# A change to a kernel

A Trainium2 kernel in raw Bass. Each change is traced through the code before it is run; then its result is given, and at the end why.

## The inputs

From the reference program:

~~~python
kernel_name = 'mk_xattn_ffn_d4_seqx_r4_2f8135'
~~~

The reference program's inputs, by name, type and shape:

~~~text
x: float32 [8, 112, 512]
ctx_2048: float32 [8, 375, 512]
mask_BxSx4224_bf0: bool [8, 112, 1056]
L0_xattn_wq: float32 [512, 512]
L0_xattn_wk: float32 [512, 512]
L0_xattn_wv: float32 [512, 512]
L0_xattn_wo: float32 [512, 512]
L0_ffn_w_gate: float32 [2048, 512]
L0_ffn_w_up: float32 [2048, 512]
L0_ffn_w_down: float32 [512, 2048]
L1_xattn_wq: float32 [512, 2048]
L1_xattn_wk: float32 [512, 512]
L1_xattn_wv: float32 [512, 512]
L1_xattn_wo: float32 [2048, 512]
L1_xattn_wk_ctx: float32 [512, 512]
L1_xattn_wv_ctx: float32 [512, 512]
L1_xattn_q_norm_w: float32 [128]
L1_xattn_k_norm_w: float32 [128]
L1_ffn_w_gate: float32 [2048, 512]
L1_ffn_w_up: float32 [2048, 512]
L1_ffn_w_down: float32 [512, 2048]
L2_xattn_Wq: float32 [512, 512]
L2_xattn_Wg: float32 [512, 512]
L2_xattn_bg: float32 [512]
L2_xattn_Wkv: float32 [1024, 512]
L2_xattn_Wo: float32 [512, 512]
L2_ffn_weight: float32 [512, 512]
L2_ffn_bias: float32 [512]
L3_xattn_wq: float32 [512, 512]
L3_xattn_bq: float32 [512]
L3_xattn_wkv: float32 [1024, 512]
L3_xattn_bkv: float32 [1024]
L3_xattn_wp: float32 [512, 512]
L3_xattn_bp: float32 [512]
L3_ffn_gate_cp: float32 [8134]
L3_ffn_up_cp: float32 [8134]
L3_ffn_down_cp: float32 [8134]
~~~

## The kernel

This version passes the check below. Parts that the changes do not touch are left out, as marked.

~~~python
from contextlib import ExitStack
import concourse.bass as bass
from concourse import mybir
F32 = mybir.dt.float32
BF16 = mybir.dt.bfloat16
ALU = mybir.AluOpType
ACT = mybir.ActivationFunctionType
AX = mybir.AxisListType.X
RADD = bass.bass_isa.ReduceOp.add
P = 128
NB, T, D = 8, 112, 512
S, SP, NS = 375, 125, 3
KT = D // P
SK = S + T
F = 2048
FT, FC = F // P, F // 512
HD, NH, NG = 128, 16, 4
HW = 32
# ... lines 19 to 22 left out
KEYS = [(0, SP), (SP, SP), (2 * SP, SP), (S, T)]
class Ring:
    def __init__(self, filled, drained, banks, order):
        self.sem_filled, self.sem_drained = filled, drained
        slot = {n: banks[j % len(banks)][0] for j, (n, _) in enumerate(order)}
        self.bank = {n: banks[j % len(banks)][1] for j, (n, _) in enumerate(order)}
        self.count, self.before, last = {}, {}, {}
        for i in range(NB + max(lag for _, lag in order)):
            for n, lag in order:
                if 0 <= i - lag < NB:
                    self.before[i - lag, n] = last.get(slot[n])
                    self.count[i - lag, n] = last[slot[n]] = len(self.count) + 1
    def wait_filled(self, eng, b, n):
        eng.wait_ge(self.sem_filled, self.count[b, n])
    def wait_drained(self, eng, b, n):
        eng.wait_ge(self.sem_drained, self.count[b, n])
    def wait_free(self, eng, b, n):
        if self.before[b, n] is not None:
            eng.wait_ge(self.sem_drained, self.before[b, n])
class Chain:
    def __init__(self, sem):
        self.eng, self.sem, self.n = None, sem, 0
# ... lines 45 to 51 left out
class Area:
    def __init__(self, region, at=0):
        self.region, self.at = region, at
    def get(self, n, /, rows=P, dt=F32, **dims):
        words = n if dt is F32 else (n + 1) // 2
        assert self.at + words <= self.region.shape[1], (self.at + words, self.region.shape)
        v = self.region[0:rows, self.at:self.at + words]
        self.at += words
        if dt is not F32:
            v = v.bitcast(dt)
        if dims:
            names = " ".join(dims)
            v = v.rearrange(f"p ({names}) -> p {names}", **dims)
        return v
def transposes(pe, pieces, idn):
    for dst, src in pieces:
        k = src.shape[0]
        ins = pe.transpose(dst, src, idn[0:k, 0:k])
    return ins
def product(pe, dst, pairs):
    for k, (lhs, rhs) in enumerate(pairs):
        ins = pe.matmul(dst, lhs, rhs, start=k == 0, stop=k == len(pairs) - 1)
    return ins
def build(nc, io, out, upto=8):
    with ExitStack() as ctx:
        def sb(name, shape, dt=F32):
            return ctx.enter_context(nc.sbuf_tensor(name, shape, dt))
        def dram(name, shape, dt=F32):
            return nc.dram_tensor(name, shape, dt, kind="Internal").ap()
        sems = {}
        def sem(name):
# ... lines 83 to 89 stand in the diff
        WK = sb("WK", [P, 11264])
        small = sb("small", [P, 3200 // 4])
        xr = X[0:T, :].rearrange("p (b d) -> p b d", b=NB)
        sm = Area(small)
        ident = sm.get(P)
        identb = sm.get(P, dt=BF16)
        ones = sm.get(P)
        neghalf = sm.get(4)
        knw = sm.get(1)
        bk3 = sm.get(KT)
        headmask = sm.get(4)
        wsum = sm.get(32, m=8, c=4)
        wtot = sm.get(16, m=8, c=2)
# ... lines 103 to 107 left out
        tok = sm.get(64)
        blockmask = sm.get(P)
        d_k1 = dram("d_k1", [P, NB, NG * S])
        d_v1 = dram("d_v1", [SP, NB, NS * D])
        d_kv2 = dram("d_kv2", [P, NB, KT * 132])
        d_k3 = dram("d_k3", [P, NB, KT * S])
        d_v3 = dram("d_v3", [SP, NB, NS * D])
# ... lines 115 to 119 left out
        def rings(stage, a_banks, a_order, d_banks, d_order, o_banks=None, o_order=None):
            def ring(tag, banks, order):
                return Ring(sem(f"{stage}_{tag}_filled"), sem(f"{stage}_{tag}_drained"),
                            [(i, bank[i]) for i in banks], order)
            rs = [ring("act", a_banks, a_order), ring("dve", d_banks, d_order)]
            if o_order:
                rs.append(ring("out", o_banks, o_order))
            return rs
# ... lines 128 to 130 left out
        dve_chain, pool_chain = Chain(sem("dve_step")), Chain(sem("pool_step"))
# ... lines 132 to 156 left out
        def add_to_x(dve, ring, b, scale=None):
            ring.wait_filled(dve, b, "y")
            y = ring.bank["y"][0:T, :]
            if scale is None:
                ins = dve.tensor_tensor(xr[:, b, :], y, xr[:, b, :], ALU.add)
            else:
                ins = dve.scalar_tensor_tensor(xr[:, b, :], y, scale, xr[:, b, :], ALU.mult, ALU.add)
            ins.then_inc(ring.sem_drained, 1)
# ... lines 165 to 181 left out
        def context_part():
# ... lines 183 to 199 left out
            a_order, d_order, steps = [], [], []
# ... lines 201 to 236 left out
            def store(sp, b):
                for ring, g, name, dst, src in (
# ... lines 239 to 243 left out
                    ring.wait_drained(sp, b, g)
                    sp.dma_start(dst, src.rearrange("p a e -> p (a e)")).then_inc(sem(name), 16)
            def pe(pe):
                for b in range(NB):
                    pe.wait_ge(sem(f"context_ctxT{b % 2}"), 16 * (b // 2 + 1))
                    for name in steps:
# ... lines 250 to 255 left out
                        ring = dve_ring if kind in ("k2", "v3", "kv") else act_ring
                        dst = ring.bank[name]
                        if kind in ("k1", "v1", "k2", "v2", "v3"):
                            w = dict(k1=wk1, v1=wv1, k2=wkv2[:, :, 0:D], v2=wkv2[:, :, D:2 * D],
                                     v3=wkv3[:, :, D:2 * D])[kind]
                            ring.wait_free(pe, b, name)
                            ins = product(pe, dst[0:SP, :], [(ctxT[:, b % 2, kt, j * SP:(j + 1) * SP], w[:, kt, :])
                                                             for kt in range(KT)])
                        elif kind == "T":
                            pe.wait_ge(sem("context_kn"), NS * b + j + 1)
                            ring.wait_free(pe, b, name)
                            ins = transposes(pe, [(dst[:, g * SP:(g + 1) * SP], kn[:, g * P:(g + 1) * P])
                                                  for g in range(NG)], ident)
                        elif kind == "k3":
                            ring.wait_free(pe, b, name)
                            ins = product(pe, dst[:, 0:S], [(wkv3[:, kt, j * P:(j + 1) * P], ctxT[:, b % 2, kt, :])
                                                            for kt in range(KT)])
                        else:
# ... lines 274 to 276 left out
                            ring.wait_free(pe, b, name)
# ... lines 278 to 283 left out
                        ins.then_inc(ring.sem_filled, 1)
            def act(act):
                act.wait_ge(sem("context_small"), 16 * 7)
                act.copy(identb, ident).then_inc(sem("context_identb"), 1)
                for b in range(NB):
                    for name, _ in a_order:
# ... lines 290 to 314 left out
                        ins.then_inc(act_ring.sem_drained, 1)
                        if kind == "v2":
# ... lines 317 to 320 left out
                            act.activation(ex, low, ACT.Exp).then_inc(sem("context_exp"), 1)
# ... lines 322 to 329 left out
            def dve(dve):
                link = dve_chain.on(dve)
                dve.wait_ge(sem("context_small"), 16 * 7)
                for b in range(NB):
                    for s in range(NS):
# ... lines 335 to 350 left out
                        dve.scalar_tensor_tensor(fk[:, s, :], k2, 0.0, ex, ALU.max, ALU.add
                                                 ).then_inc(dve_ring.sem_drained, 1)
# ... lines 353 to 355 left out
                        dve.tensor_tensor(v3o[:, s, :], dve_ring.bank[f"v3_{s}"][0:SP, :], bv3, ALU.add
                                          ).then_inc(dve_ring.sem_drained, 1)
                    for a in range(2):
# ... lines 359 to 366 left out
                        ins.then_inc(dve_ring.sem_drained, 1)
                    if b < 6:
                        dve.wait_ge(sem("context_abs"), b + 1)
                        dve.tensor_reduce(wtot[:, b, 0:1], wsum[:, b, :], AX, ALU.add).then_inc(sem("context_sum"), 1)
# ... lines 371 to 416 left out
        def weights_part():
# ... lines 418 to 490 left out
            def act(act):
# ... lines 492 to 495 left out
                def ways(i):
                    if i >= 2:
                        act.wait_ge(sem("spline_w_ready"), last_group(i - 2) + 1)
                    for j in range(4):
                        ins = act.activation(u[:, i % 2, 0, j * P:(j + 1) * P], way, ACT.Relu,
                                             bias=knot[:, i // 16, 4 * (i % 16) + j:4 * (i % 16) + j + 1])
# ... lines 502 to 584 left out
        def attention0(stage, n):
# ... lines 586 to 590 left out
            qT, kT = A.get(KT * T, kt=KT, t=T), A.get(KT * T, kt=KT, t=T)
# ... lines 592 to 594 left out
            prob = A.get(SK, rows=T)
            probT = A.get(4 * T, i=4, t=T)
            o = A.get(D, rows=T)
            oT = A.get(KT * T, kt=KT, t=T)
            nmax, total, inv = tok[0:T, 0:1], tok[0:T, 2:4], tok[0:T, 4:5]
            scale = float(D) ** -0.5
# ... lines 601 to 675 left out
            def act(act):
# ... lines 677 to 681 left out
                for b0, b1, b2 in iterations(3):
# ... lines 683 to 687 left out
                    if b1 is not None:
# ... lines 689 to 691 left out
                        act.activation(prob, act_ring.bank["s"][0:T, 0:SK], ACT.Exp, bias=nmax, scale=scale,
                                       accum_out=total[:, b1 % 2:b1 % 2 + 1]).then_inc(act_ring.sem_drained, 1)
# ... lines 694 to 733 left out
        def ternary_ffn(stage, n, m0, qb, silu, hadamard):
# ... lines 735 to 739 left out
            xi = A.get(D, rows=T, dt=BF16)
            xiT = A.get(KT * T, dt=BF16, kt=KT, t=T)
# ... lines 742 to 752 left out
            amax, cx, rx = tok[0:T, 0:2], tok[0:T, 2:6], tok[0:T, 6:7]
# ... lines 754 to 759 left out
            both = [g for c in range(FC) for g in ([gates[c], hT_g[c]] if hadamard else [gates[c], hiTs[c]])]
# ... lines 761 to 948 left out
        def attention1(stage, n):
            wq = Area(R1).get(WF, kt=KT, f=F)
            kT = Area(R1, 8192).get(NG * SK, g=NG, k=SK)
# ... lines 952 to 960 left out
            qT = A.get(2 * 4 * T, s=2, h=4, t=T)
            ctxV = A.get(NS * D, rows=SP, n=NS, e=D)
            vnew = A.get(D, rows=T)
            prob = A.get(3 * SK, rows=T, s=3, k=SK)
            probT = A.get(2 * 4 * T, s=2, i=4, t=T)
            o = A.get(D, rows=T)
            oT = A.get(FT * T, ft=FT, t=T)
# ... lines 968 to 973 left out
            nmax = tok[0:T, 20:23]
            total = tok[0:T, 24:32].rearrange("p (s h) -> p s h", s=2)
            inv = tok[0:T, 32:36]
            mx = tok[0:T, 36:39]
# ... lines 978 to 989 left out
            steps = [("kn", 0), ("vn", 0), ("q", 0), ("y", 0), ("kT", 0), ("qT", 0)] + sum(heads, [])
# ... lines 991 to 997 left out
            act_order, pt_order, out_order = [], [], []
            for kind, j in steps:
                lag = lag_of.get(kind, 1)
# ... lines 1001 to 1008 left out
            act_ring, pt_ring, out_ring = rings(stage, range(4), act_order, range(4, 6), pt_order,
# ... lines 1010 to 1054 left out
                            pe.wait_ge(sem(f"{stage}_rotated"), 5 * b + (1 if kind == "kT" else 2 + j))
# ... lines 1056 to 1103 left out
            def act(act):
                x_ready(act, n)
                for i in range(NB + 2):
                    for kind, j in steps:
# ... lines 1108 to 1121 left out
                        elif kind == "s":
                            act.wait_ge(sem(f"{stage}_max"), NH * b + j + 1)
                            act.activation(prob[:, j % 3, :], src[0:T, 0:SK], ACT.Exp, bias=nmax[:, j % 3:j % 3 + 1],
                                           scale=rq[:, (j // 4) % 2, j % 4:j % 4 + 1],
                                           accum_out=total[:, (j // 4) % 2, j % 4:j % 4 + 1]
                                           ).then_inc(act_ring.sem_drained, 1)
                        else:
                            dst = dict(kT=kT[:, :, S:SK], qT=qT[:, j % 2], oT=oT[:, 4 * j:4 * j + 4, :], xnT=xnT)[kind]
                            act.copy(dst, src[:, 0:4 * T].rearrange("p (h t) -> p h t", h=4)
                                     ).then_inc(act_ring.sem_drained, 1)
            def dve(dve):
# ... lines 1133 to 1147 left out
                def rotate(b, name, k, c, s):
                    act_ring.wait_drained(dve, b, name)
                    dve.tensor_reduce(ss, four(sq), AX, ALU.add).then_inc(sem(f"{stage}_squares"), 1)
# ... lines 1151 to 1164 left out
                for i in range(NB + 2):
                    for kind, j in steps:
# ... lines 1167 to 1173 left out
                        elif kind == "s":
# ... lines 1175 to 1177 left out
                            dve.tensor_tensor(nmax[:, j % 3:j % 3 + 1], m, rq[:, (j // 4) % 2, j % 4:j % 4 + 1],
                                              ALU.mult).then_inc(sem(f"{stage}_max"), 1)
                        elif kind == "pT":
                            pt_ring.wait_filled(dve, b, f"pT{j}")
# ... lines 1182 to 1184 left out
                            dve.tensor_copy(probT[0:T, j % 2, NS, :], src[0:T, NS * T:4 * T]
                                            ).then_inc(pt_ring.sem_drained, 1)
                        elif kind == "o" and j % 4 == 3:
# ... lines 1188 to 1190 left out
                            out_ring.wait_filled(dve, b, f"o{g}")
                            if 4 * b + g:
                                k = 4 * b + g - 1
                                act_ring.wait_filled(dve, k // 4, f"oT{k % 4}")
                            dve.tensor_tensor(four(o), out_ring.bank[f"o{g}"][0:T, :].rearrange("p (h e) -> p h e", h=4),
                                              inv.unsqueeze(2).to_broadcast([T, 4, P]), ALU.mult
                                              ).then_inc(out_ring.sem_drained, 1)
# ... lines 1198 to 1221 left out
        def attention2(stage, n):
# ... lines 1223 to 1235 left out
            oT = A.get(KT * T, kt=KT, t=T)
# ... lines 1237 to 1252 left out
            def pe(pe):
                x_ready(pe, n)
                pe.wait_ge(sem(f"{stage}_weights"), 48)
                for b0, b1, b2, b3 in iterations(4):
# ... lines 1257 to 1261 left out
                    if b2 is not None:
                        dve_ring.wait_drained(pe, b2, "q")
                        act_ring.wait_free(pe, b2, "fqT")
                        transposes(pe, [(act_ring.bank["fqT"][:, kt * T:(kt + 1) * T], fq[:, kt * P:(kt + 1) * P])
                                        for kt in range(KT)], ident).then_inc(act_ring.sem_filled, 1)
# ... lines 1267 to 1279 left out
                    if b3 is not None:
                        pe.wait_ge(sem(f"{stage}_o"), b3 + 1)
                        act_ring.wait_free(pe, b3, "oT")
                        transposes(pe, [(act_ring.bank["oT"][:, kt * T:(kt + 1) * T], o[:, kt * P:(kt + 1) * P])
                                        for kt in range(KT)], ident).then_inc(act_ring.sem_filled, 1)
                    if b0 is not None:
                        pe.wait_ge(sem(f"{stage}_xn"), b0 + 1)
                        act_ring.wait_free(pe, b0, "xnT")
                        transposes(pe, [(act_ring.bank["xnT"][:, kt * T:(kt + 1) * T], xn[:, kt * P:(kt + 1) * P])
                                        for kt in range(KT)], ident).then_inc(act_ring.sem_filled, 1)
                    if b3 is not None:
                        act_ring.wait_drained(pe, b3, "oT")
# ... lines 1292 to 1294 left out
            def act(act):
                x_ready(act, n)
                def drain(b, g, dst):
                    act_ring.wait_filled(act, b, g)
                    act.copy(dst, act_ring.bank[g][:, 0:KT * T].rearrange("p (m t) -> p m t", m=KT)
                             ).then_inc(act_ring.sem_drained, 1)
                for b0, b1, b2, b3 in iterations(4):
                    if b1 is not None:
                        act.wait_ge(sem(f"{stage}_low"), b1 + 1)
                        act.activation(ex, low, ACT.Exp).then_inc(sem(f"{stage}_exp"), 1)
                    if b2 is not None:
                        drain(b2, "fqT", fqT)
                    if b1 is not None:
# ... lines 1308 to 1310 left out
                        act.activation(gate[:, b1 % 2, :], gl, ACT.Tanh, scale=0.5).then_inc(sem(f"{stage}_gate"), 1)
                    if b3 is not None:
                        drain(b3, "oT", oT)
                    if b0 is not None:
                        drain(b0, "xnT", xnT)
            def dve(dve):
# ... lines 1317 to 1320 left out
                for b0, b1, b2, b3 in iterations(4):
# ... lines 1322 to 1331 left out
                    if b1 is not None:
# ... lines 1333 to 1335 left out
                        dve.scalar_tensor_tensor(fq, q, 0.0, ex, ALU.max, ALU.add).then_inc(dve_ring.sem_drained, 1)
# ... lines 1337 to 1339 left out
                        dve.tensor_tensor(gl, dve_ring.bank["g"][0:T, :], bg, ALU.add
                                          ).then_inc(dve_ring.sem_drained, 1)
                    if b2 is not None:
                        for a in range(2):
                            dve_ring.wait_filled(dve, b2, f"a{a}")
                            both = dve_ring.bank[f"a{a}"][0:T, 0:264].rearrange("p (c e) -> p c e", c=2)
# ... lines 1346 to 1348 left out
                            if a == 0:
                                if b2:
                                    act_ring.wait_filled(dve, b2 - 1, "oT")
                            for c in range(2):
                                ins = dve.tensor_tensor(
                                    o[:, (2 * a + c) * P:(2 * a + c + 1) * P].rearrange("p (h e) -> p h e", h=4),
                                    both[:, c, 0:P].rearrange("p (h e) -> p h e", h=4),
                                    za[:, c, :].unsqueeze(2).to_broadcast([T, 4, HW]), ALU.mult)
                            ins.then_inc(dve_ring.sem_drained, 1)
# ... lines 1358 to 1369 left out
        def ternary_layer(stage, n):
            w = Area(R1, 6144).get(KT * D, kt=KT, e=D)
            A = Area(WK)
            xn = A.get(D, rows=T)
            xnT = A.get(2 * KT * T, s=2, kt=KT, t=T)
            bias = A.get(D, rows=T)
            t = A.get(D, rows=T)
            act_ring, dve_ring = rings(stage, range(4), [("xnT", 0)], range(4, 8), [("y", 1)])
            updates.append(dve_ring)
            def load(sp):
                sp.dma_start(w.rearrange("p a b -> p (a b)"), d_w2).then_inc(sem(f"{stage}_weights"), 16)
            def sync(sp):
                x_ready(sp, n)
                sp.dma_start(bias, io.bias2.to_broadcast([T, D])).then_inc(sem(f"{stage}_bias"), 16)
            def pe(pe):
                x_ready(pe, n)
                pe.wait_ge(sem(f"{stage}_weights"), 16)
                for b0, b1 in iterations(2):
                    if b0 is not None:
                        pe.wait_ge(sem(f"{stage}_xn"), b0 + 1)
                        act_ring.wait_free(pe, b0, "xnT")
                        transposes(pe, [(act_ring.bank["xnT"][:, kt * T:(kt + 1) * T], xn[:, kt * P:(kt + 1) * P])
                                        for kt in range(KT)], ident).then_inc(act_ring.sem_filled, 1)
                    if b1 is not None:
                        act_ring.wait_drained(pe, b1, "xnT")
                        dve_ring.wait_free(pe, b1, "y")
                        product(pe, dve_ring.bank["y"][0:T, :], [(xnT[:, b1 % 2, kt, :], w[:, kt, :]) for kt in range(KT)]
                                ).then_inc(dve_ring.sem_filled, 1)
            def act(act):
                x_ready(act, n)
                for b in range(NB):
# ... lines 1401 to 1403 left out
                    act.copy(xnT[:, b % 2], act_ring.bank["xnT"][:, 0:KT * T].rearrange("p (m t) -> p m t", m=KT)
                             ).then_inc(act_ring.sem_drained, 1)
            def dve(dve):
# ... lines 1407 to 1410 left out
                for b0, b1 in iterations(2):
# ... lines 1412 to 1414 left out
                        ln_apply(dve, n, b0, xn).then_inc(sem(f"{stage}_xn"), 1)
                        if b0 + 1 < NB:
                            ln_stats(dve, link, n, b0 + 1)
                    if b1 is not None:
                        link(dve.tensor_tensor(xr[:, b1, :], xr[:, b1, :], bias, ALU.add))
                        add_to_x(dve, dve_ring, b1, ws[0:T, 6:7])
            def pool(pool):
                x_ready(pool, n)
                link = pool_chain.on(pool)
                for b in range(NB):
                    ln_power(pool, link, n, b)
            return dict(load=load, sync=sync, pe=pe, act=act, dve=dve, pool=pool)
        def attention3(stage, n):
# ... lines 1428 to 1472 stand in the diff
                    sp.dma_start(w.rearrange("p a b -> p (a b)"), d_wi[i]).then_inc(sem(f"{stage}_weights"), 16)
                    sp.dma_start(s, d_ws[i]).then_inc(sem(f"{stage}_weights"), 16)
            def sync(sp, load_next):
                x_ready(sp, n)
                sp.dma_start(bq, io.bq3.to_broadcast([T, D])).then_inc(sem(f"{stage}_bias"), 16)
# ... lines 1478 to 1488 stand in the diff
                        load_next(sp, b - 1)
            def pe(pe):
                x_ready(pe, n)
                pe.wait_ge(sem(f"{stage}_weights"), 64)
                for i in range(NB + 2):
                    for kind, j, lag in steps:
# ... lines 1495 to 1544 stand in the diff
            def act(act):
                x_ready(act, n)
# ... lines 1547 to 1571 stand in the diff
                ln_stats(dve, link, n, 0)
                dve.wait_ge(sem(f"{stage}_bias"), 32)
                def scale_of(v, c):
                    link(dve.tensor_reduce(am, v, AX, ALU.max, apply_absolute_value=True))
                    link(dve.tensor_scalar(c, am, 1.0 / 127.0, 1e-8, ALU.mult, ALU.max))
                    link(dve.reciprocal(rr, c))
                    link(dve.tensor_scalar(v, v, rr, MAGIC, ALU.mult, ALU.add))
                for i in range(NB + 2):
                    for kind, j, lag in steps:
                        b = i - lag
                        if not 0 <= b < NB:
                            continue
                        if kind == "q":
                            out_ring.wait_filled(dve, b, "q")
                            link(dve.scalar_tensor_tensor(yb, out_ring.bank["q"][0:T, :], cx[:, b % 2:b % 2 + 1], sq,
# ... lines 1587 to 1612 stand in the diff
                            scale_of(xn, cx[:, b % 2:b % 2 + 1])
# ... lines 1614 to 1620 stand in the diff
                                ln_stats(dve, link, n, b + 1)
                        elif kind == "y":
                            out_ring.wait_filled(dve, b, "y")
                            link(dve.tensor_tensor(xr[:, b, :], xr[:, b, :], bp, ALU.add))
                            link(dve.scalar_tensor_tensor(yb, out_ring.bank["y"][0:T, :], co[:, b % 2:b % 2 + 1], sp_,
                                                          ALU.mult, ALU.mult))
                            dve.tensor_tensor(xr[:, b, :], xr[:, b, :], yb, ALU.add).then_inc(out_ring.sem_drained, 1)
            def pool(pool):
                x_ready(pool, n)
                link = pool_chain.on(pool)
                for b in range(NB):
                    ln_power(pool, link, n, b)
            return dict(load=load, sync=sync, pe=pe, act=act, dve=dve, pool=pool)
        def spline_ffn(stage, n):
            W = Area(R0)
            wg, wu = (W.get(WF, kt=KT, f=F) for _ in range(2))
            wd = W.get(WF, ft=FT, e=D)
            A = Area(WK)
# ... lines 1639 to 1645 left out
            act_ring, dve_ring = rings(stage, range(4), order + [("xnT", 0)],
                                       range(4, 8), [(f"u{c}", 1) for c in range(FC)] + [("y", 2)])
            updates.append(dve_ring)
# ... lines 1649 to 1651 left out
            def pe(pe):
                x_ready(pe, n)
                pe.wait_ge(sem(f"{stage}_weights"), 48)
                for b0, b1, b2 in iterations(3):
                    for c in range(FC):
                        if b1 is not None:
                            act_ring.wait_drained(pe, b1, "xnT")
                            for w, ring, g in ((wg, act_ring, f"g{c}"), (wu, dve_ring, f"u{c}")):
                                ring.wait_free(pe, b1, g)
                                product(pe, ring.bank[g][0:T, :],
                                        [(xnT[:, kt, :], w[:, kt, c * 512:(c + 1) * 512]) for kt in range(KT)]
                                        ).then_inc(ring.sem_filled, 1)
                        if b2 is not None:
                            dve_ring.wait_drained(pe, b2, f"u{FC - 1}")
                            act_ring.wait_free(pe, b2, f"h{c}")
                            transposes(pe, [(act_ring.bank[f"h{c}"][:, j * T:(j + 1) * T],
                                             h[:, (4 * c + j) * P:(4 * c + j + 1) * P]) for j in range(4)], ident
                                       ).then_inc(act_ring.sem_filled, 1)
                    if b0 is not None:
                        pe.wait_ge(sem(f"{stage}_xn"), b0 + 1)
                        act_ring.wait_free(pe, b0, "xnT")
                        transposes(pe, [(act_ring.bank["xnT"][:, kt * T:(kt + 1) * T], xn[:, kt * P:(kt + 1) * P])
                                        for kt in range(KT)], ident).then_inc(act_ring.sem_filled, 1)
                    if b2 is not None:
                        act_ring.wait_drained(pe, b2, f"h{FC - 1}")
                        dve_ring.wait_free(pe, b2, "y")
                        product(pe, dve_ring.bank["y"][0:T, :], [(hT[:, ft, :], wd[:, ft, :]) for ft in range(FT)]
                                ).then_inc(dve_ring.sem_filled, 1)
            def act(act):
                x_ready(act, n)
                def drain(b, g, dst):
                    act_ring.wait_filled(act, b, g)
                    act.copy(dst, act_ring.bank[g][:, 0:4 * T].rearrange("p (j t) -> p j t", j=4)
                             ).then_inc(act_ring.sem_drained, 1)
                for b0, b1, b2 in iterations(3):
                    for c in range(FC):
                        if b1 is not None:
# ... lines 1689 to 1694 left out
                            act.activation(th[:, c % 2, :], src, ACT.Tanh, scale=0.5
                                           ).then_inc(act_ring.sem_drained, 1)
# ... lines 1697 to 1700 left out
            def dve(dve):
# ... lines 1702 to 1704 left out
                for b0, b1, b2 in iterations(3):
# ... lines 1706 to 1711 left out
                    if b1 is not None:
                        for c in range(FC):
# ... lines 1714 to 1720 left out
                            dve.tensor_tensor(piece, dve_ring.bank[f"u{c}"][0:T, :], piece, ALU.mult
                                              ).then_inc(dve_ring.sem_drained, 1)
# ... lines 1723 to 1822 left out
def kernel(**inputs):
# ... lines 1824 to 1845 left out
    a = dict(
# ... lines 1847 to 1862 left out
        ident=np.eye(P, dtype=f32), ones=np.ones((P, P), f32),
        blockmask=(head[:, None] == head[None, :]).astype(f32),
        headmask=(head[:, None] == np.arange(4)[None, :]).astype(f32),
# ... lines 1866 to 1875 left out
~~~

## The check

Each version is built for the chip and then run in the instruction-level simulator with its race detector on. The run must end, and the outputs must be finite and agree with the reference within bounds. A version can fail by a data race, a semaphore race, a deadlock, NaN or inf, wrong values, a read of memory that it has not written, or a refusal by the build. The simulator fills memory that was never written with NaN and refuses most reads of bytes that still belong to an earlier tile.

## Change 1, to the kernel above

~~~diff
--- before.py
+++ after.py
@@ -83,7 +83,8 @@
             if name not in sems:
                 sems[name] = ctx.enter_context(nc.semaphore(name))
             return sems[name]
-        bank = [ctx.enter_context(nc.psum_tensor(f"bank{i}", [P, 512], F32)) for i in range(8)]
+        psum = ctx.enter_context(nc.psum_tensor("psum", [P, 8 * 512], F32))
+        bank = [psum[:, i * 512:(i + 1) * 512] for i in range(8)]
         X = sb("X", [P, NB * D])
         R0 = sb("R0", [P, 24576])
         R1 = sb("R1", [P, 12288])
@@ -1428,45 +1429,49 @@
             W = Area(R1, 8192)
             wq, wp = (W.get(KT * D, dt=BF16, kt=KT, e=D) for _ in range(2))
             sq, sp_ = W.get(D, rows=T), W.get(D, rows=T)
+            V = [Area(R1, a * NS * D).get(NS * D, rows=SP, n=NS, e=D) for a in range(2)]
+            qm = Area(R1, 2 * NS * D).get(2 * NH * T, s=2, c=KT, j=4, t=T)
             A = Area(WK)
             xn = A.get(D, rows=T)
             xi = A.get(D, rows=T, dt=BF16)
             xiT = A.get(KT * T, dt=BF16, kt=KT, t=T)
             kT = A.get(2 * KT * S, s=2, kt=KT, k=S)
-            V = [Area(R1, a * NS * D).get(NS * D, rows=SP, n=NS, e=D) for a in range(2)]
             q = A.get(D, rows=T)
-            qT = A.get(2 * KT * T, s=2, kt=KT, t=T)
-            prob = A.get(3 * S, rows=T, s=3, k=S)
-            probT = A.get(2 * NS * T, rows=SP, s=2, i=NS, t=T)
+            prob = A.get(6 * S, rows=T, s=3, j=2, k=S)
+            probT = A.get(4 * NS * T, rows=SP, s=2, j=2, i=NS, t=T)
+            oT = A.get(KT * T, c=KT, t=T)
             o = A.get(D, rows=T)
             oi = A.get(D, rows=T, dt=BF16)
             oiT = A.get(KT * T, dt=BF16, kt=KT, t=T)
             bq, bp, yb = A.get(D, rows=T), A.get(D, rows=T), A.get(D, rows=T)
             scale = float(HW) ** -0.5
-            nmax = tok[0:T, 0:3]
-            total = tok[0:T, 4:20], tok[0:T, 48:64]
-            inv = tok[0:T, 20:36]
-            mx, am, rr = tok[0:T, 44:47], tok[0:T, 37:38], tok[0:T, 38:39]
-            cx, co = tok[0:T, 40:42], tok[0:T, 42:44]
+            nmax = tok[0:T, 0:6].rearrange("p (s j) -> p s j", s=3)
+            mx = tok[0:T, 6:8]
+            total = tok[0:T, 8:24], tok[0:T, 24:40]
+            inv = tok[0:T, 40:56]
+            am, rr = tok[0:T, 56:57], tok[0:T, 57:58]
+            cx, co = tok[0:T, 58:60], tok[0:T, 60:62]
+            NPAIR = NH // 2
             steps = []
-            for h in range(NH):
-                steps.append(("s", h, 1))
-                steps.append(("pT", h - 2, 1) if h >= 2 else ("pT", NH + h - 2, 2))
-                steps.append(("o", h - 3, 1) if h >= 3 else ("o", NH + h - 3, 2))
-                steps += {4: [("oi", 0, 2)], 6: [("oiT", 0, 2), ("norm", 0, 0)], 7: [("xi", 0, 0)], 8: [("y", 0, 2)],
-                          10: [("xiT", 0, 0)], 11: [("q", 0, 0)], 13: [("qT", 0, 0)]}.get(h, [])
-            act_order, pt_order, out_order = [], [], []
+            for p in range(NPAIR):
+                steps.append(("s", p, 1))
+                if p == 3:
+                    steps.append(("ot", 0, 2))
+                steps.append(("pT", p - 2, 1) if p >= 2 else ("pT", NPAIR + p - 2, 2))
+                steps.append(("o", p - 3, 1) if p >= 3 else ("o", NPAIR + p - 3, 2))
+                steps += {1: [("norm", 0, 0)], 2: [("xi", 0, 0)], 3: [("xiT", 0, 0), ("oi", 0, 2)], 4: [("q", 0, 0)],
+                          5: [("oiT", 0, 2)], 6: [("qT", 0, 0), ("y", 0, 2)]}.get(p, [])
+            even_order, odd_order, out_order = [], [], []
             for kind, j, lag in steps:
-                if kind in ("oiT", "qT", "s", "xiT"):
-                    act_order.append((kind + str(j), lag))
-                elif kind == "pT":
-                    pt_order.append((f"pT{j}", lag))
-                elif kind in ("q", "y"):
+                if kind == "pT":
+                    even_order.append((f"pT{2 * j}", lag))
+                    odd_order.append((f"pT{2 * j + 1}", lag))
+                elif kind in ("xiT", "oiT", "qT"):
+                    odd_order.append((kind, lag))
+                elif kind in ("ot", "q", "y"):
                     out_order.append((kind, lag))
-                elif kind == "o" and j == NH - 1:
-                    out_order.append(("o", lag))
-            act_ring, pt_ring, out_ring = rings(stage, range(4), act_order, range(4, 6), pt_order,
-                                                (6, 7, 7), out_order)
+            s_ring, even_ring = rings(stage, range(4), [(f"s{h}", 1) for h in range(NH)], (4,), even_order)
+            odd_ring, o_ring, out_ring = rings(f"{stage}b", (5,), odd_order, (6,), [("o", 2)], (7,), out_order)
             updates.append(out_ring)
             def load(sp):
                 for i, (w, s) in enumerate(((wq, sq), (wp, sp_))):
@@ -1478,11 +1483,11 @@
                 sp.dma_start(bp, io.bp3.to_broadcast([T, D])).then_inc(sem(f"{stage}_bias"), 16)
                 for b in range(NB):
                     if b >= 2:
-                        act_ring.wait_filled(sp, b - 2, f"s{NH - 1}")
+                        s_ring.wait_filled(sp, b - 2, f"s{NH - 1}")
                     sp.dma_start(kT[:, b % 2], d_k3[:, b].rearrange("p (c k) -> p c k", c=KT)
                                  ).then_inc(sem(f"{stage}_ctxK{b % 2}"), 16)
                     if b >= 2:
-                        out_ring.wait_filled(sp, b - 2, "o")
+                        o_ring.wait_filled(sp, b - 2, "o")
                     sp.dma_start(V[b % 2], d_v3[:, b].rearrange("p (n e) -> p n e", n=NS)
                                  ).then_inc(sem(f"{stage}_ctxV{b % 2}"), 16)
                     if 1 <= b <= 3:
@@ -1495,50 +1500,62 @@
                         b = i - lag
                         if not 0 <= b < NB:
                             continue
-                        name = kind + str(j)
                         if kind == "q":
-                            act_ring.wait_drained(pe, b, "xiT0")
+                            odd_ring.wait_drained(pe, b, "xiT")
                             out_ring.wait_free(pe, b, "q")
                             product(pe, out_ring.bank["q"][0:T, :], [(xiT[:, kt, :], wq[:, kt, :]) for kt in range(KT)]
                                     ).then_inc(out_ring.sem_filled, 1)
                         elif kind == "qT":
                             out_ring.wait_drained(pe, b, "q")
-                            act_ring.wait_free(pe, b, name)
-                            transposes(pe, [(act_ring.bank[name][:, kt * T:(kt + 1) * T], q[:, kt * P:(kt + 1) * P])
-                                            for kt in range(KT)], ident).then_inc(act_ring.sem_filled, 1)
+                            odd_ring.wait_free(pe, b, "qT")
+                            transposes(pe, [(odd_ring.bank["qT"][:, kt * T:(kt + 1) * T], q[:, kt * P:(kt + 1) * P])
+                                            for kt in range(KT)], ident).then_inc(odd_ring.sem_filled, 1)
                         elif kind in ("oiT", "xiT"):
                             pe.wait_ge(sem(f"{stage}_{kind[:-1]}"), b + 1)
-                            act_ring.wait_free(pe, b, name)
-                            dst = act_ring.bank[name][:, :].bitcast(BF16)
+                            odd_ring.wait_free(pe, b, kind)
+                            dst = odd_ring.bank[kind][:, :].bitcast(BF16)
                             src = oi if kind == "oiT" else xi
                             transposes(pe, [(dst[:, kt * T:(kt + 1) * T], src[:, kt * P:(kt + 1) * P])
-                                            for kt in range(KT)], identb).then_inc(act_ring.sem_filled, 1)
+                                            for kt in range(KT)], identb).then_inc(odd_ring.sem_filled, 1)
                         elif kind == "s":
                             if j == 0:
                                 pe.wait_ge(sem(f"{stage}_ctxK{b % 2}"), 16 * (b // 2 + 1))
-                                act_ring.wait_drained(pe, b, "qT0")
-                            act_ring.wait_free(pe, b, name)
-                            rows = slice(j % 4 * HW, j % 4 * HW + HW)
-                            product(pe, act_ring.bank[name][0:T, 0:S], [(qT[rows, b % 2, j // 4, :],
-                                                                             kT[rows, b % 2, j // 4, :])]
-                                    ).then_inc(act_ring.sem_filled, 1)
+                                odd_ring.wait_drained(pe, b, "qT")
+                            for h in (2 * j, 2 * j + 1):
+                                s_ring.wait_free(pe, b, f"s{h}")
+                                product(pe, s_ring.bank[f"s{h}"][0:T, 0:S],
+                                        [(qm[:, b % 2, h // 4, h % 4, :], kT[:, b % 2, h // 4, :])]
+                                        ).then_inc(s_ring.sem_filled, 1)
                         elif kind == "pT":
-                            act_ring.wait_drained(pe, b, f"s{j}")
-                            pt_ring.wait_free(pe, b, name)
-                            transposes(pe, [(pt_ring.bank[name][0:SP, t * T:(t + 1) * T],
-                                             prob[:, (NH * b + j) % 3, t * SP:(t + 1) * SP]) for t in range(NS)], ident
-                                       ).then_inc(pt_ring.sem_filled, 1)
+                            for a, ring in enumerate((even_ring, odd_ring)):
+                                h = 2 * j + a
+                                s_ring.wait_drained(pe, b, f"s{h}")
+                                ring.wait_free(pe, b, f"pT{h}")
+                                transposes(pe, [(ring.bank[f"pT{h}"][0:SP, t * T:(t + 1) * T],
+                                                 prob[:, (NPAIR * b + j) % 3, a, t * SP:(t + 1) * SP])
+                                                for t in range(NS)], ident).then_inc(ring.sem_filled, 1)
                         elif kind == "o":
                             if j == 0:
                                 pe.wait_ge(sem(f"{stage}_ctxV{b % 2}"), 16 * (b // 2 + 1))
-                                out_ring.wait_free(pe, b, "o")
-                            pt_ring.wait_drained(pe, b, f"pT{j}")
-                            ins = product(pe, out_ring.bank["o"][0:T, j * HW:(j + 1) * HW],
-                                          [(probT[:, j % 2, t, :], V[b % 2][:, t, j * HW:(j + 1) * HW]) for t in range(NS)])
-                            if j == NH - 1:
-                                ins.then_inc(out_ring.sem_filled, 1)
+                                o_ring.wait_free(pe, b, "o")
+                            even_ring.wait_drained(pe, b, f"pT{2 * j}")
+                            odd_ring.wait_drained(pe, b, f"pT{2 * j + 1}")
+                            for t in range(NS):
+                                for a in range(2):
+                                    h = 2 * j + a
+                                    ins = pe.matmul(o_ring.bank["o"][h % 4 * HW:(h % 4 + 1) * HW,
+                                                                     h // 4 * T:(h // 4 + 1) * T],
+                                                    V[b % 2][:, t, h * HW:(h + 1) * HW], probT[:, j % 2, a, t, :],
+                                                    start=t == 0, stop=t == NS - 1)
+                            if j == NPAIR - 1:
+                                ins.then_inc(o_ring.sem_filled, 1)
+                        elif kind == "ot":
+                            o_ring.wait_drained(pe, b, "o")
+                            out_ring.wait_free(pe, b, "ot")
+                            transposes(pe, [(out_ring.bank["ot"][0:T, c * P:(c + 1) * P], oT[:, c, :])
+                                            for c in range(KT)], ident).then_inc(out_ring.sem_filled, 1)
                         elif kind == "y":
-                            act_ring.wait_drained(pe, b, "oiT0")
+                            odd_ring.wait_drained(pe, b, "oiT")
                             out_ring.wait_free(pe, b, "y")
                             product(pe, out_ring.bank["y"][0:T, :], [(oiT[:, kt, :], wp[:, kt, :]) for kt in range(KT)]
                                     ).then_inc(out_ring.sem_filled, 1)
@@ -1547,25 +1564,38 @@
                 for i in range(NB + 2):
                     for kind, j, lag in steps:
                         b = i - lag
-                        name = kind + str(j)
-                        if not 0 <= b < NB or name not in act_ring.bank:
+                        if not 0 <= b < NB:
                             continue
-                        act_ring.wait_filled(act, b, name)
-                        src = act_ring.bank[name]
                         if kind == "s":
-                            act.wait_ge(sem(f"{stage}_max"), NH * b + j + 1)
+                            k = (NPAIR * b + j) % 3
+                            act.wait_ge(sem(f"{stage}_max"), NPAIR * b + j + 1)
                             if j == 0 and b >= 2:
                                 act.wait_ge(sem(f"{stage}_inverse"), b - 1)
-                            k = (NH * b + j) % 3
-                            act.activation(prob[:, k, :], src[0:T, 0:S], ACT.Exp, bias=nmax[:, k:k + 1],
-                                           scale=scale, accum_out=total[b % 2][:, j:j + 1]
-                                           ).then_inc(act_ring.sem_drained, 1)
-                        else:
-                            if kind == "qT":
-                                dst, src = qT[:, b % 2], src[:, 0:4 * T]
-                            else:
-                                dst, src = (oiT if kind == "oiT" else xiT), src[:, :].bitcast(BF16)[:, 0:4 * T]
-                            act.copy(dst, src.rearrange("p (h t) -> p h t", h=4)).then_inc(act_ring.sem_drained, 1)
+                            for a in range(2):
+                                h = 2 * j + a
+                                s_ring.wait_filled(act, b, f"s{h}")
+                                act.activation(prob[:, k, a, :], s_ring.bank[f"s{h}"][0:T, 0:S], ACT.Exp,
+                                               bias=nmax[:, k, a:a + 1], scale=scale, accum_out=total[b % 2][:, h:h + 1]
+                                               ).then_inc(s_ring.sem_drained, 1)
+                        elif kind == "pT":
+                            h = 2 * j + 1
+                            odd_ring.wait_filled(act, b, f"pT{h}")
+                            act.copy(probT[:, j % 2, 1], odd_ring.bank[f"pT{h}"][0:SP, 0:NS * T]
+                                     .rearrange("p (i t) -> p i t", i=NS)).then_inc(odd_ring.sem_drained, 1)
+                        elif kind == "o" and j == NPAIR - 1:
+                            o_ring.wait_filled(act, b, "o")
+                            act.copy(oT, o_ring.bank["o"][:, 0:KT * T].rearrange("p (c t) -> p c t", c=KT)
+                                     ).then_inc(o_ring.sem_drained, 1)
+                        elif kind == "qT":
+                            odd_ring.wait_filled(act, b, "qT")
+                            src = odd_ring.bank["qT"][:, 0:KT * T].rearrange("p (c t) -> p c t", c=KT)
+                            for a in range(4):
+                                ins = act.activation(qm[:, b % 2, :, a, :], src, ACT.Copy, scale=headmask[:, a:a + 1])
+                            ins.then_inc(odd_ring.sem_drained, 1)
+                        elif kind in ("oiT", "xiT"):
+                            odd_ring.wait_filled(act, b, kind)
+                            act.copy(oiT if kind == "oiT" else xiT, odd_ring.bank[kind][:, :].bitcast(BF16)[:, 0:4 * T]
+                                     .rearrange("p (h t) -> p h t", h=4)).then_inc(odd_ring.sem_drained, 1)
             def dve(dve):
                 x_ready(dve, n)
                 link = dve_chain.on(dve)
@@ -1587,26 +1617,27 @@
                                                           ALU.mult, ALU.mult))
                             dve.tensor_tensor(q, yb, bq, ALU.add).then_inc(out_ring.sem_drained, 1)
                         elif kind == "s":
-                            act_ring.wait_filled(dve, b, f"s{j}")
-                            k = (NH * b + j) % 3
-                            m = mx[:, k:k + 1]
-                            link(dve.tensor_reduce(m, act_ring.bank[f"s{j}"][0:T, 0:S], AX, ALU.max, negate=True))
-                            dve.tensor_scalar(nmax[:, k:k + 1], m, scale, None, ALU.mult
+                            s_ring.wait_filled(dve, b, f"s{2 * j + 1}")
+                            k = (NPAIR * b + j) % 3
+                            both = psum[0:T, 2 * j % 4 * 512:(2 * j % 4 + 2) * 512].rearrange("p (j k) -> p j k", j=2)
+                            link(dve.tensor_reduce(mx, both[:, :, 0:S], AX, ALU.max, negate=True))
+                            dve.tensor_scalar(nmax[:, k, :], mx, scale, None, ALU.mult
                                               ).then_inc(sem(f"{stage}_max"), 1)
                         elif kind == "pT":
-                            pt_ring.wait_filled(dve, b, f"pT{j}")
-                            dve.tensor_copy(probT[:, j % 2], pt_ring.bank[f"pT{j}"][0:SP, 0:NS * T]
-                                            .rearrange("p (i t) -> p i t", i=NS)).then_inc(pt_ring.sem_drained, 1)
-                        elif kind == "o" and j == NH - 1:
-                            act_ring.wait_drained(dve, b, f"s{j}")
+                            h = 2 * j
+                            even_ring.wait_filled(dve, b, f"pT{h}")
+                            dve.tensor_copy(probT[:, j % 2, 0], even_ring.bank[f"pT{h}"][0:SP, 0:NS * T]
+                                            .rearrange("p (i t) -> p i t", i=NS)).then_inc(even_ring.sem_drained, 1)
+                        elif kind == "ot":
+                            s_ring.wait_drained(dve, b, f"s{NH - 1}")
                             dve.reciprocal(inv, total[b % 2]).then_inc(sem(f"{stage}_inverse"), 1)
                             dve.wait_ge(sem(f"{stage}_inverse"), b + 1)
-                            out_ring.wait_filled(dve, b, "o")
+                            out_ring.wait_filled(dve, b, "ot")
                             dve.tensor_tensor(o.rearrange("p (h e) -> p h e", h=NH),
-                                              out_ring.bank["o"][0:T, :].rearrange("p (h e) -> p h e", h=NH),
+                                              out_ring.bank["ot"][0:T, :].rearrange("p (h e) -> p h e", h=NH),
                                               inv.unsqueeze(2).to_broadcast([T, NH, HW]), ALU.mult
                                               ).then_inc(out_ring.sem_drained, 1)
-                            out_ring.wait_drained(dve, b, "o")
+                            out_ring.wait_drained(dve, b, "ot")
                             scale_of(o, co[:, b % 2:b % 2 + 1])
                         elif kind == "norm":
                             link(ln_apply(dve, n, b, xn))
@@ -1614,7 +1645,7 @@
                         elif kind in ("oi", "xi"):
                             v, vi = (o, oi) if kind == "oi" else (xn, xi)
                             if b:
-                                act_ring.wait_filled(dve, b - 1, f"{kind}T0")
+                                odd_ring.wait_filled(dve, b - 1, f"{kind}T")
                             dve.tensor_scalar(vi, v, -MAGIC, 127.0, ALU.add, ALU.min
                                               ).then_inc(sem(f"{stage}_{kind}"), 1)
                             if kind == "xi" and b + 1 < NB:
~~~

### Trace

1. The diff, hunk by hunk.
   - Eight PSUM tensors become one, `psum` [128, 4096], with `bank[i]` as column slices.
   - Buffers: `V` stays in R1, `qm` is new in R1, and `prob`, `probT` and `oT` are resized or new in WK. `qT` goes and the `tok` columns are redealt.
   - Steps go by pairs. Five rings: `s_ring` on banks 0-3, `even_ring` 4, `odd_ring` 5, `o_ring` 6, `out_ring` 7.
   - `sync`: two waits are renamed.
   - `pe`: scores contract over 128 rows of `qm`, `o` is built transposed, and `ot` turns it back.
   - `act`: two exps per pair, odd `probT`, `oT`, and masked `qm` copies.
   - `dve`: one reduce over two banks, a two-column `mx`, even `probT`, and `ot` normalisation.

2. Do the banks still match? 8 x 512 fp32 words is 16 KiB per partition, so slice i is exactly bank i. Earlier uses index `bank[n][...]`, which a slice accepts. `Area.get` already bitcasts column slices, so the `bitcast(BF16)` of bank 5 has the same form.

3. Space in WK, in words: 512+256+224+3000+512+2250+1344+448+512+256+224+1536 = 11074, and WK has 11264. In R1, V takes 0-3072, `qm` is 2·16·112 = 3584 words at 3072-6656, and W starts at 8192 and ends at 11264 of 12288. Everything fits.

4. Does `qm` hit another stage's bytes? `ternary_layer` holds `w` at 6144-8192, which overlaps 6144-6656. ACT writes `qm` only after `x_ready(act, n)`. That body is left out; every stage puts its y ring in `updates`, and the y products are the last readers of `w`. Spline weights go to R0. On the printed lines the overlap is ordered.

5. `tok`: nmax 0-6, mx 6-8, totals 8-24 and 24-40, inv 40-56, am 56, rr 57, cx 58-60, co 60-62. These are disjoint and stay below 64.

6. Step order by p: p0 s0, pT6(lag 2), o5(2); p1 s1, pT7(2), o6(2), norm; p2 s2, pT0, o7(2), xi; p3 s3, ot(2), pT1, o0, xiT, oi(2); p4 s4, pT2, o1, q; p5 s5, pT3, o2, oiT(2); p6 s6, pT4, o3, qT, y(2); p7 s7, pT5, o4. The odd ring's list is pT13, pT15, pT1, pT3, xiT, pT5, pT7, oiT, pT9, qT, pT11. PE fills it and ACT drains it in that order. DVE drains the even ring, and ot, q, y in `out_ring`, in step order. Counts agree with increments, and each semaphore has one incrementing engine.

7. Deadlock at p2/p3? PE at ot needs `o_ring.wait_drained(pe, b, "o")`. ACT reaches that copy after exp s2 and the pT0 copy. These need max 2 from DVE and PE fills already issued at p2. DVE reaches max 2 after waits on earlier fills. PE q at p4 needs ot drained by DVE, which needs only s15 of that b and ot filled. xiT needs xi from p2, and oiT at p5 needs oi from p3. No cycle appears.

8. Accumulation in bank 6. Pair j=0 writes partitions 0-31 and 32-63, columns 0-111, with t outside a: h0 start, h1 start, then both accumulate. Does h1's start clear h0's bits? The Trainium skill, on PSUM, says a start clears the bank only on the quadrants written and that groups in different quadrants are independent. Heads 2j and 2j+1 always sit in different quadrants. Pair j=2 restarts quadrant 0 at columns 112-223 when h0 is finished, and only bits are cleared, so h0's data stays. All matmuls have K = 125 from partition 0, so no second row tile is involved. The last, h15, lands at 96-127, columns 336-447.

9. Values: V [125, 32] against probT [125, 112] gives [32, 112]. `oT[:, c, :]` has partition a·32+e, so its transpose puts head 4c+a at column h·32+e, as `inv` expects. For scores, `qm` keeps only rows of head a, provided `headmask` marks 32-row groups. Its `head` line is left out, but four columns over 128 rows with HW = 32 fit. The loading DMA is among those ACT waits for in `context_small` by all printed signs.

10. Do the operands suit the engines? A Copy with a `[P,1]` scale fits ScalarE's scale pointer. The reduce reads a [112, 2, 375] view over two PSUM banks, one PSUM input, which VectorE may read. `2 * j % 4` gives 0 or 2, matching slots h % 4.

11. Score banks: DVE waits for s{2j+1}. Matmuls complete in program order, so s{2j} is there too. ACT waits for `max` 8b+j+1 before reading. PE reuses the banks after ACT drained pair j-2. No two engines meet in a bank.

12. nmax slot k: is exp of pair g-3, odd head, done before DVE rewrites it? s{2g+1} filled requires odd head g-2 drained, which follows g-3 on ACT. This closes. For prob slot k, ACT itself waited for the odd fill of pT(g-3), issued after the even transposes.

13. probT slot j%2: the fill of pT j follows o(j-2) on PE; at the wrap pT0 follows o6. oT: o filled for b follows ot b-1. qm[b%2]: the fill of qT b+2 follows all scores of b, and s0 waits `qT` drained, on the last of four in-order ACT copies. total: `_inverse` >= b-1 covers b-2. kT and V reloads wait s15 and o filled of b-2.

14. mx is now one slot. `tensor_scalar(nmax[:, k, :], mx...)` of pair g reads it, and the reduce of g+1 overwrites it. `link` covers the read after the write. The later write against the earlier read has only DVE order: s filled for g+1 reaches back to max g-1, not g. Could that be a fault? The Trainium skill's VectorE page says the next op does not start until the pipe empties, and warns only of read-after-write. A reader issued earlier has taken its two columns before the later reduce, 750 elements long, writes its result. By the engine's behaviour this holds; a stricter detector remains a risk.

15. Weighing: the counts, slots, quadrants and spaces close. The riskiest new access is the quadrant-wise accumulation in bank 6, closed by `h % 4 * HW` keeping the two open groups in separate quadrants; the single `mx` comes next, resting on VectorE order. The forecast is that the run ends with correct values.

Verdict before the run: it passes the check (chance of passing: 77 in 100).

### Result

The version failed with a data race.

~~~text
RaceCondition: Single-core race (core 0)
WRITE(small) without proper synchronization with prior op READ(small) which is DVE instruction #2264, but this WRITE is only synchronized with DVE instructions through #2263.
Prior Instruction I-17884 : DVE TensorScalarPtr wait:S[dve_step]>=787 out=[dt.float32@small_set+419:[[800, 112], [1, 2]]] in=[dt.float32@small_set+425:[[800, 112], [1, 2]], 0.1767766952966369] op0=AluOpType.mult reverse0=False op1=AluOpType.bypass reverse1=False apply_transpose=False is_tensor_scalar_addr=False is_scalar_tensor_tensor=False is_tensor_tensor_scan=False negate_second_output=False  update:S[att3_max]++1
Current Instruction I-17886 : DVE TensorReduce wait:S[att3_act_filled]>=4 out=[dt.float32@small_set+425:[[800, 112], [1, 2]]] in=[dt.float32@psum_set+1024:[[4096, 112], [512, 2], [1, 375]]] op=AluOpType.max axis=AxisListType.X negate=True  update:S[dve_step]++1
~~~

## Trying a fix

Step 14 found this fault. TensorScalarPtr #2264 reads `mx` at `small_set+425`; TensorReduce, waiting for `att3_act_filled` >= 4, rewrites it, ordered only through #2263. DVE must wait for the `att3_max` increment that this reader makes.

~~~diff
--- before.py
+++ after.py
@@ -1624,4 +1624,5 @@
                             dve.tensor_scalar(nmax[:, k, :], mx, scale, None, ALU.mult
                                               ).then_inc(sem(f"{stage}_max"), 1)
+                            dve.wait_ge(sem(f"{stage}_max"), NPAIR * b + j + 1)
                         elif kind == "pT":
                             h = 2 * j
~~~

The count `NPAIR * b + j + 1` is the one ACT already awaits, and DVE alone raises it, so the next reduce follows the read of `mx` and no cycle arises. No space is added. The reuse of `yb`, `o`, `xn` and `inv`, other DVE scratch, is ordered by ring waits or `link`. The remaining risk is a later fault hidden by this early stop, such as the quadrant accumulation in bank 6 or the R1 overlap behind `x_ready`. Chance of passing: 84 in 100.

The patched version passed the check.

The pass confirms that waiting on `att3_max` closes the race; the patched version was not run on a chip. It cures the fault by ordering the next reduce after the read. The wait also holds the DVE work between two pairs behind the read; one just before `tensor_reduce` would not. Nor was a wait the only cure, as "DVE must wait" suggests: with two slots of `mx`, used in turn, the fill that step 14 traced back to max g-1 would order each reuse. The forecast's appeal to `link` rests on a left-out body; the message shows only that the reduce raises `dve_step` and that `TensorScalarPtr` waits for it.

## Why change 1 failed

The deciding rule is the check's: on VectorE, a write to bytes that an earlier instruction of that engine reads must be ordered behind that read by a wait or an explicit drain. The old kernel had three slots: before head j+3, DVE had passed the fill of `pT{j}`, which needs `s{j}` drained and so its maximum.

On a chip, not run: the Trainium skill's VectorE page measures stale data for a same-engine read-after-write, and this is a write-after-read. Harm looks unlikely but is not excluded.

The trace in hindsight. Step 14 went wrong. It named the exact pair of instructions and the distance that the ring wait reaches, "s filled for g+1 reaches back to max g-1, not g", then closed with "By the engine's behaviour this holds". It did keep "a stricter detector remains a risk", but the forecast of a pass relied on the check accepting DVE issue order for a write after a read. It also took "the next op does not start until the pipe empties" without the same page's caveat that a next op not held starts earlier.

The printed code showed the difference: the slots fell from three to one, while the reader's only increment stayed on `_max`, which reaches DVE through ACT's drain and a PE refill. For pair 1 of batch 0, `before` is `None` for `s2` and `s3`, so no such chain exists at all. Step 15 was wrong in turn that the slots close and that the run ends with correct values, and it ranked bank 6 accumulation above this open item; that accumulation is unchanged in the patched version. The `nmax` argument in step 12 is sound.

To carry over. When a change reduces the slots of a scratch tile, trace a semaphore path from the last reader of a slot to its next writer, same engine included, beginning with the first trip where ring waits are absent. Under this check, issue order on the Vector queue does not close a write after a read.
